# A change to a kernel

A Trainium2 kernel in Tile for eight cores. Each change is traced through the code before it is run; then its result is given, and at the end why.

## The reference

~~~python
import numpy as np
import jax
import jax.numpy as jnp
def _softmax(x, axis=-1):
    return jax.nn.softmax(x, axis=axis)
def _gelu(x):
    return jax.nn.gelu(x, approximate=True)
def _silu(x):
    return jax.nn.silu(x)
def _sigmoid(x):
    return jax.nn.sigmoid(x)
def _layernorm(x, axis=-1, eps=1e-05):
    m = jnp.mean(x, axis=axis, keepdims=True)
    v = jnp.var(x, axis=axis, keepdims=True)
    return (x - m) / jnp.sqrt(v + eps)
def _scatter_add(tgt, idx, src, axis=0):
    return tgt.at[idx].add(src)
def _segment_sum(src, seg, n):
    return jax.ops.segment_sum(src, seg, n)
kernel_name = 'mk_seq_postln_d1_jaxref_r4_e8eba2'
def setup_float32(seed: int=0):
    np.random.seed(seed)
    _w = jnp.asarray
    def _L0_attn_setup():
        import jax, jax.numpy as jnp
        import numpy as np
        B, N, D, BS = (2, 1024, 512, 64)
        def rms_norm(x):
            eps = jnp.asarray(jnp.finfo(x.dtype).eps, x.dtype)
            return x * jax.lax.rsqrt(jnp.mean(x * x, axis=-1, keepdims=True) + eps)
        def la_kernel(q, k, v, bs):
            b, n, d = q.shape
            T = n // bs
            qc = q.reshape(b, T, bs, d).transpose(1, 0, 2, 3)
            kc = k.reshape(b, T, bs, d).transpose(1, 0, 2, 3)
            vc = v.reshape(b, T, bs, d).transpose(1, 0, 2, 3)
            mask = jnp.tril(jnp.ones((bs, bs), q.dtype))
            def step(kv, qkv):
                qt, kt, vt = qkv
                s = jnp.einsum('bid,bjd->bij', qt, kt) * mask
                ot = jnp.einsum('bij,bjd->bid', s, vt) + jnp.einsum('bid,bde->bie', qt, kv)
                kv = kv + jnp.einsum('bjd,bje->bde', kt, vt)
                return (kv, ot)
            kv0 = jnp.zeros((b, d, d), q.dtype)
            _, o = jax.lax.scan(step, kv0, (qc, kc, vc))
            return o.transpose(1, 0, 2, 3).reshape(b, n, d)
        key = jax.random.key(0)
        ks = jax.random.split(key, 6)
        scale = 0.02
        x = jax.random.normal(ks[0], (B, N, D), jnp.float32)
        Wq = jax.random.normal(ks[1], (D, D), jnp.float32) * scale
        Wk = jax.random.normal(ks[2], (D, D), jnp.float32) * scale
        Wv = jax.random.normal(ks[3], (D, D), jnp.float32) * scale
        Wg = jax.random.normal(ks[4], (D, D), jnp.float32) * scale
        Wp = jax.random.normal(ks[5], (D, D), jnp.float32) * scale
        return {'x': x, 'Wq': Wq, 'Wk': Wk, 'Wv': Wv, 'Wg': Wg, 'Wp': Wp}
    _L0_attn_in = _L0_attn_setup()
    def _L0_ffn_setup():
        import jax, jax.numpy as jnp
        import numpy as np
        D_MODEL = 512
        D_EXPERT = 2048
        EPS = 1e-08
        def ternary_quant(w):
            scale = jnp.mean(jnp.abs(w)) + EPS
            q = jnp.clip(jnp.round(w / scale), -1.0, 1.0) * scale
            return w + jax.lax.stop_gradient(q - w)
        key = jax.random.key(0)
        k_x, k_up, k_gate, k_down = jax.random.split(key, 4)
        std_in = 1.0 / np.sqrt(D_MODEL)
        std_exp = 1.0 / np.sqrt(D_EXPERT)
        return {'x': jax.random.normal(k_x, (4, 512, D_MODEL), dtype=jnp.float32), 'W_up': jax.random.normal(k_up, (D_EXPERT, D_MODEL), dtype=jnp.float32) * std_in, 'W_gate': jax.random.normal(k_gate, (D_EXPERT, D_MODEL), dtype=jnp.float32) * std_in, 'W_down': jax.random.normal(k_down, (D_MODEL, D_EXPERT), dtype=jnp.float32) * std_exp}
    _L0_ffn_in = _L0_ffn_setup()
    _d = {'L0_attn_x': _L0_attn_in['x'], 'L0_attn_Wq': _L0_attn_in['Wq'], 'L0_attn_Wk': _L0_attn_in['Wk'], 'L0_attn_Wv': _L0_attn_in['Wv'], 'L0_attn_Wg': _L0_attn_in['Wg'], 'L0_attn_Wp': _L0_attn_in['Wp'], 'L0_ffn_W_up': _L0_ffn_in['W_up'], 'L0_ffn_W_gate': _L0_ffn_in['W_gate'], 'L0_ffn_W_down': _L0_ffn_in['W_down']}
    _x0 = _d['L0_attn_x']
    _d['L0_attn_x'] = jax.random.normal(jax.random.fold_in(jax.random.key(0), 1), (1, 4096, 512), dtype=_x0.dtype)
    del _x0
    return _d
def reference_float32(L0_attn_x, L0_attn_Wq, L0_attn_Wk, L0_attn_Wv, L0_attn_Wg, L0_attn_Wp, L0_ffn_W_up, L0_ffn_W_gate, L0_ffn_W_down):
    def _L0_attn_ref(x, Wq, Wk, Wv, Wg, Wp):
        import jax, jax.numpy as jnp
        import numpy as np
        B, N, D, BS = (2, 1024, 512, 64)
        def rms_norm(x):
            eps = jnp.asarray(jnp.finfo(x.dtype).eps, x.dtype)
            return x * jax.lax.rsqrt(jnp.mean(x * x, axis=-1, keepdims=True) + eps)
        def la_kernel(q, k, v, bs):
            b, n, d = q.shape
            T = n // bs
            qc = q.reshape(b, T, bs, d).transpose(1, 0, 2, 3)
            kc = k.reshape(b, T, bs, d).transpose(1, 0, 2, 3)
            vc = v.reshape(b, T, bs, d).transpose(1, 0, 2, 3)
            mask = jnp.tril(jnp.ones((bs, bs), q.dtype))
            def step(kv, qkv):
                qt, kt, vt = qkv
                s = jnp.einsum('bid,bjd->bij', qt, kt) * mask
                ot = jnp.einsum('bij,bjd->bid', s, vt) + jnp.einsum('bid,bde->bie', qt, kv)
                kv = kv + jnp.einsum('bjd,bje->bde', kt, vt)
                return (kv, ot)
            kv0 = jnp.zeros((b, d, d), q.dtype)
            _, o = jax.lax.scan(step, kv0, (qc, kc, vc))
            return o.transpose(1, 0, 2, 3).reshape(b, n, d)
        xn = rms_norm(x)
        q = jax.nn.silu(jnp.einsum('bnd,od->bno', xn, Wq))
        k = jax.nn.silu(jnp.einsum('bnd,od->bno', xn, Wk))
        v = jax.nn.silu(jnp.einsum('bnd,od->bno', xn, Wv))
        g = jax.nn.sigmoid(jnp.einsum('bnd,od->bno', xn, Wg))
        o = la_kernel(q, k, v, BS) * g
        return jnp.einsum('bnd,od->bno', o, Wp)
    def _L0_ffn_ref(x, W_up, W_gate, W_down):
        import jax, jax.numpy as jnp
        import numpy as np
        D_MODEL = 512
        D_EXPERT = 2048
        EPS = 1e-08
        def ternary_quant(w):
            scale = jnp.mean(jnp.abs(w)) + EPS
            q = jnp.clip(jnp.round(w / scale), -1.0, 1.0) * scale
            return w + jax.lax.stop_gradient(q - w)
        wu = ternary_quant(W_up)
        wg = ternary_quant(W_gate)
        wd = ternary_quant(W_down)
        up = jnp.einsum('bsd,ed->bse', x, wu)
        gate = jnp.einsum('bsd,ed->bse', x, wg)
        hidden = jax.nn.silu(up) * gate
        return jnp.einsum('bse,de->bsd', hidden, wd)
    x = L0_attn_x
    x = _layernorm(x + _L0_attn_ref(x, L0_attn_Wq, L0_attn_Wk, L0_attn_Wv, L0_attn_Wg, L0_attn_Wp), axis=-1)
    x = _layernorm(x + _L0_ffn_ref(x, L0_ffn_W_up, L0_ffn_W_gate, L0_ffn_W_down), axis=-1)
    return x
_drawn_inputs = setup_float32
def setup_float32(seed=0):
    import zlib
    import numpy as np
    out = dict(_drawn_inputs(seed))
    spreads = {}
    factors = {}
    for name, (base, spread) in spreads.items():
        noise = np.random.default_rng([zlib.crc32(name.encode()), seed]).standard_normal(out[name].shape)
        drawn = base * np.exp(spread * noise) if base else spread * noise
        out[name] = jnp.asarray(drawn.astype(out[name].dtype))
    for name, factor in factors.items():
        out[name] = (out[name] * factor).astype(out[name].dtype)
    return out
def setup_inputs():
    return {k: jnp.asarray(v).astype(jnp.bfloat16) for k, v in setup_float32(0).items()}
def reference(**inputs):
    out = reference_float32(**{k: v.astype(jnp.float32) for k, v in inputs.items()})
    return jax.tree.map(lambda v: v.astype(jnp.bfloat16), out)
~~~

## The kernel

This version passes the check below.

~~~python
from contextlib import ExitStack
import concourse.bass as bass
import concourse.tile as tile
from concourse import mybir
from concourse.bass_isa import ReduceOp as RED
from concourse.libnrt import PhysicalAddress, get_dma_mask_from_physical, logical_to_physical_core_id
AF = mybir.ActivationFunctionType
ALU = mybir.AluOpType
AX = mybir.AxisListType
ET = mybir.EngineType
F32 = mybir.dt.float32
BF16 = mybir.dt.bfloat16
I32 = mybir.dt.int32
MESH = ("core_a", "core_b", "hbm")
GROUPS = [list(range(8))]
RMS_EPS = 1.1920928955078125e-07
LN_EPS = 1e-5
Q_EPS = 1e-8
MAGIC = float(0x5F3759DF)
def input_shard_spec():
    return {
        "L0_attn_x": (None, MESH, None),
        "L0_attn_Wg": (("core_a", "core_b"), "hbm"),
        "L0_attn_Wp": (("core_a", "core_b"), "hbm"),
        "L0_ffn_W_up": (MESH, None),
        "L0_ffn_W_gate": (MESH, None),
        "L0_ffn_W_down": (None, MESH),
    }
def kernel(tc, ins, outs):
    nc = tc.nc
    x_d = ins["L0_attn_x"]
    out_d = outs[0]
    P = 128
    H = 256
    with (
        tc.sbuf_pool(name="sb", bufs=1) as sb,
        tc.sbuf_pool(name="wk", bufs=2) as wk,
        tc.psum_pool(name="ptp", bufs=2) as ptp,
        tc.psum_pool(name="pmm", bufs=6) as pmm,
        tc.manual_schedule(engines={ET.PE, ET.Activation, ET.DVE, ET.SP, ET.Pool}),
        ExitStack() as stack,
    ):
        def S(shape, dt, name, tag=None):
            return sb.tile(shape, dt, name=name, tag=tag or name)
        def mm_tile():
            return pmm.tile([P, 512], F32, name="mm")
        def tp_tile():
            return ptp.tile([P, 1024], BF16, name="tp")
        xT = S([P, 4, 512], BF16, "xT")
        wT = {n: S([P, 4, 512], BF16, f"w{n}T") for n in "kvq"}
        gp_nat = S([P, 2, 256], BF16, "gp_nat")
        g_loc = S([P, 264], BF16, "g_loc")
        p_loc = S([P, 256], BF16, "p_loc")
        ugT = S([P, 2, 4, 256], BF16, "ugT")
        dT = S([P, 2, 512], BF16, "dT")
        x_sb = S([P, 4, 512], BF16, "x_sb")
        xv = x_d[0].rearrange("(t p) d -> p t d", p=P)
        nc.sync.dma_start(out=x_sb[:, 0:2, :], in_=xv[:, 0:2, :])
        for c in (0, H):
            nc.sync.dma_start_transpose(out=wT["k"][:, :, c : c + H], in_=ins["L0_attn_Wk"][c : c + H, :])
        nc.sync.dma_start_transpose(out=xT[:, :, H:512], in_=x_d[0][H:512, :])
        nc.sync.dma_start_transpose(out=wT["v"][:, :, 0:H], in_=ins["L0_attn_Wv"][0:H, :])
        nc.sync.dma_start(out=x_sb[:, 2:4, :], in_=xv[:, 2:4, :])
        nc.sync.dma_start_transpose(out=wT["v"][:, :, H:512], in_=ins["L0_attn_Wv"][H:512, :])
        nc.sync.dma_start_transpose(out=wT["q"][:], in_=ins["L0_attn_Wq"][:, :])
        nc.sync.dma_start_transpose(out=ugT[:, 0], in_=ins["L0_ffn_W_up"][:, :])
        nc.sync.dma_start_transpose(out=ugT[:, 1], in_=ins["L0_ffn_W_gate"][:, :])
        nc.sync.dma_start_transpose(out=dT[:], in_=ins["L0_ffn_W_down"][:, :])
        warm = S([P, 512], BF16, "warm")
        nc.vector.memset(warm[:], 0.0)
        tiny = S([P, 1], F32, "tiny")
        nc.vector.memset(tiny[:], 1.0)
        tiny2 = S([P, 1], F32, "tiny2")
        nc.vector.memset(tiny2[:], 1.0)
        eps = S([P, 1], F32, "eps")
        nc.vector.memset(eps[:], LN_EPS)
        eps4 = S([P, 1], F32, "eps4")
        nc.vector.memset(eps4[:], 4.0 * LN_EPS)
        nc.scalar.activation(out=tiny[:], in_=tiny[:], func=AF.Silu)
        ident = S([P, P], BF16, "ident")
        nc.gpsimd.memset(ident[:], 1.0)
        nc.gpsimd.affine_select(out=ident[:], in_=ident[:], compare_op=ALU.is_equal, fill=0.0, base=0, pattern=[[1, P]], channel_multiplier=-1)
        ones = S([P, P], BF16, "ones")
        nc.vector.memset(ones[:], 1.0)
        cmask = S([P, 3 * P], BF16, "cmask")
        g_all = S([P, 8, 264], BF16, "g_all")
        p_all = S([P, 8, 2, P], BF16, "p_all")
        ug_loc = [S([P, 1024], BF16, f"ug_loc{i}") for i in range(2)]
        ug_all = [S([P, 8, 1024], BF16, f"ug_all{i}") for i in range(2)]
        dn_loc = S([P, 1024], BF16, "dn_loc")
        dn_all = S([P, 8, 1024], BF16, "dn_all")
        kv_loc = S([P, 2048], BF16, "kv_loc")
        kv_rcv = S([P, 2048], BF16, "kv_rcv")
        pf_loc = S([P, 2048], BF16, "pf_loc")
        pf_rcv = S([P, 2048], BF16, "pf_rcv")
        o_loc = [S([P, 512], BF16, f"o_loc{t}") for t in range(4)]
        o_rcv = [S([P, 7, 512], BF16, f"o_rcv{t}") for t in range(4)]
        nc.gpsimd.memset(cmask[:], 1.0)
        for b in (0, 2):
            nc.gpsimd.affine_select(out=cmask[:, b * P : (b + 1) * P], in_=cmask[:, b * P : (b + 1) * P], compare_op=ALU.is_ge, fill=0.0, base=0, pattern=[[1, P]], channel_multiplier=-1)
        nc.gpsimd.memset(pf_loc[:, 0:H], 0.0)
        def ln_mv(parts, mv=None):
            if mv is None:
                mv = wk.tile([P, 2], F32, name="mv")[:]
            st = wk.tile([P, len(parts), 6], F32, name="st", tag=f"st{len(parts)}")
            for j, z in enumerate(parts):
                nc.vector.bn_stats(out=st[:, j, :], in_=z)
            nc.vector.bn_aggr(out=mv, in_=st[:].rearrange("p a b -> p (a b)"))
            return mv
        def ln_rstd(mv, e):
            y = wk.tile([P, 1], F32, name="y")
            nc.scalar.activation(out=y[:], in_=mv[:, 1:2], func=AF.Abs_reciprocal_sqrt, bias=e[:])
            return y[:]
        def ln_nmr(mv, y):
            nb = wk.tile([P, 1], F32, name="nb")
            nc.vector.scalar_tensor_tensor(out=nb[:], in0=mv[:, 0:1], scalar=-1.0, in1=y, op0=ALU.mult, op1=ALU.mult)
            return nb
        def ln_dve(out, z, mv, y):
            nc.vector.tensor_scalar(out=out, in0=z, scalar1=mv[:, 0:1], scalar2=y, op0=ALU.subtract, op1=ALU.mult)
        def ln_act(out, z, nb, y):
            nc.scalar.activation(out=out, in_=z, func=AF.Identity, scale=y, bias=nb[:])
        def rsqrt2(y, var, e, t):
            w = wk.tile([P, 2], F32, name="rs_t")
            nc.vector.tensor_scalar(out=t, in0=var, scalar1=e, scalar2=None, op0=ALU.add)
            nc.vector.tensor_scalar(out=y.bitcast(I32), in0=t.bitcast(I32), scalar1=-0.5, scalar2=MAGIC, op0=ALU.mult, op1=ALU.add)
            for _ in range(2):
                nc.vector.tensor_tensor(out=w[:], in0=y, in1=y, op=ALU.mult)
                nc.vector.scalar_tensor_tensor(out=w[:], in0=w[:], scalar=-0.5, in1=t, op0=ALU.mult, op1=ALU.mult)
                nc.vector.scalar_tensor_tensor(out=y, in0=w[:], scalar=1.5, in1=y, op0=ALU.add, op1=ALU.mult)
        def tr4(dst_tile, srcs):
            for i, s in enumerate(srcs):
                nc.tensor.transpose(dst_tile[:, i * P : (i + 1) * P], s, ident[:])
        def evac(eng, out, in_):
            if eng == "a":
                nc.scalar.copy(out=out, in_=in_)
            else:
                nc.vector.tensor_copy(out=out, in_=in_)
        wps = mm_tile()
        def warm_up(n):
            for _ in range(n):
                nc.tensor.matmul(wps[:], lhsT=warm[:, 0:P], rhs=warm[:], start=True, stop=True)
        warm_up(5)
        ss = S([P, 4], F32, "ss")
        msq = S([P, 4], F32, "msq")
        rx = S([P, 4], F32, "rx")
        k_sb = S([P, 4, 512], BF16, "k_sb")
        v_sb = S([P, 4, 512], BF16, "v_sb")
        def x_sq(t):
            junk = wk.tile([P, 512], BF16, name="junk")
            nc.scalar.activation(out=junk[:], in_=x_sb[:, t, :], func=AF.Square, scale=512.0**-0.5, accum_out=ss[:, t : t + 1])
        def x_bn(t):
            st = wk.tile([P, 6], F32, name="st_x")
            mv = wk.tile([P, 2], F32, name="mv_x")
            nc.vector.bn_stats(out=st[:], in_=x_sb[:, t, :])
            nc.vector.bn_aggr(out=mv[:], in_=st[:])
            nc.vector.scalar_tensor_tensor(out=ss[:, t : t + 1], in0=mv[:, 0:1], scalar=mv[:, 0:1], in1=mv[:, 1:2], op0=ALU.mult, op1=ALU.add)
        def x_r(h):
            c = slice(2 * h, 2 * h + 2)
            rsqrt2(rx[:, c], ss[:, c], RMS_EPS, msq[:, c])
        dg = S([P, 512], BF16, "dg")
        rb = S([P, 512], BF16, "rb")
        xnT = S([P, 4, 512], BF16, "xnT")
        def x_rb(h):
            c = slice(h * H, (h + 1) * H)
            for t in (2 * h, 2 * h + 1):
                nc.vector.tensor_scalar(out=dg[:, t * P : (t + 1) * P], in0=ident[:], scalar1=rx[:, t : t + 1], scalar2=None, op0=ALU.mult)
            nc.gpsimd.partition_all_reduce(rb[:, c], dg[:, c], P, RED.add)
        def x_mul(h):
            c = slice(h * H, (h + 1) * H)
            for kd in range(4):
                nc.vector.tensor_tensor(out=xnT[:, kd, c], in0=xT[:, kd, c], in1=rb[:, c], op=ALU.mult)
        def silu(dst, t, ps):
            nc.scalar.activation(out=dst[:, t, :], in_=ps[:], func=AF.Silu, scale=rx[:, t : t + 1])
        def x_tr(t, n):
            for k in range(0, 4, n):
                tp = mm_tile()[:].bitcast(BF16) if t else tp_tile()
                for i in range(n):
                    nc.tensor.transpose(tp[:, i * P : (i + 1) * P], x_sb[:, t, (k + i) * P : (k + i + 1) * P], ident[:])
                nc.vector.tensor_copy(out=xT[:, k : k + n, t * P : (t + 1) * P], in_=tp[:, 0 : n * P].rearrange("p (k n) -> p k n", k=n))
        x_sq(0)
        x_sq(1)
        x_tr(0, 2)
        x_tr(1, 4)
        kp = [mm_tile() for _ in range(4)]
        def proj(nm, ps, t, lo, hi):
            for kd in range(4):
                nc.tensor.matmul(ps[:, lo:hi], lhsT=xT[:, kd, t * P : (t + 1) * P], rhs=wT[nm][:, kd, lo:hi], start=kd == 0, stop=kd == 3)
        for c in (0, H):
            for t in (0, 1):
                proj("k", kp[t], t, c, c + H)
        x_r(0)
        x_rb(0)
        for t in (2, 3):
            proj("k", kp[t], t, 0, 512)
        for t in (0, 1):
            silu(k_sb, t, kp[t])
        for i, n in enumerate("gp"):
            nc.scalar.dma_start(out=gp_nat[:, i, :], in_=ins[f"L0_attn_W{n}"][:, :])
        x_sq(2)
        x_bn(3)
        x_mul(0)
        x_r(1)
        x_rb(1)
        x_mul(1)
        vp = [mm_tile() for _ in range(4)]
        for t, c in ((0, 0), (1, 0), (2, 0), (0, H), (1, H), (3, 0), (2, H), (3, H)):
            proj("v", vp[t], t, c, c + H)
        for t in (0, 1):
            silu(v_sb, t, vp[t])
        for t in (2, 3):
            silu(k_sb, t, kp[t])
        for t in (2, 3):
            silu(v_sb, t, vp[t])
        kT = S([P, 4, 4, P], BF16, "kT", tag="wkT")
        nc.sync.dma_start_transpose(out=kT[:].rearrange("p t k n -> p (t k) n"), in_=k_sb[:].rearrange("p t d -> p (t d)"))
        gtp = tp_tile()
        tr4(gtp, [gp_nat[:, i, k * P : (k + 1) * P] for i in range(2) for k in range(2)])
        kva = S([P, 2048], BF16, "kva")
        def kv_half(h):
            for kd in range(4):
                ps = mm_tile()
                for t in (2 * h, 2 * h + 1):
                    nc.tensor.matmul(ps[:], lhsT=k_sb[:, t, kd * P : (kd + 1) * P], rhs=v_sb[:, t, :], start=t == 2 * h, stop=t == 2 * h + 1)
                sl = slice(kd * 512, (kd + 1) * 512)
                if h == 0:
                    nc.scalar.copy(out=kva[:, sl], in_=ps[:])
                else:
                    nc.vector.tensor_tensor(out=kv_loc[:, sl], in0=ps[:], in1=kva[:, sl], op=ALU.add)
        asum = S([P, 3], F32, "asum")
        junk_w = S([P, 2, 1024], BF16, "junk_w", tag="pf2")
        def abs_sum(i, w, on_act):
            out = asum[:, i : i + 1]
            w = w.rearrange("p a b -> p (a b)")
            if on_act:
                nc.scalar.activation(out=junk_w[:, i - 1], in_=w, func=AF.Abs, accum_out=out)
            else:
                nc.vector.tensor_reduce(out=out, in_=w, axis=AX.X, op=ALU.add, apply_absolute_value=True)
        nc.vector.memset(g_loc[:, 262:264], 0.0)
        nc.vector.tensor_copy(out=g_loc[:, 0:256], in_=gtp[:, 0:256])
        nc.vector.tensor_copy(out=p_loc[:], in_=gtp[:, 256:512])
        cc = stack.enter_context(tc.collective(
            replica_groups=GROUPS,
            shared_outs=[g_all[:], p_all[:], ug_all[0][:], ug_all[1][:], dn_all[:], kv_rcv[:], pf_rcv[:], *[o[:] for o in o_rcv]],
            sems=10,
        ))
        sem = list(cc.sems)
        def bcast(dst, src, s, **kw):
            inc = cc.remote_dma_broadcast_einops(dst, src, remote_sem=sem[s], **kw)
            cc.wait_inc(sem[s], inc, acquire=[dst])
        kv_half(0)
        kv_half(1)
        abs_sum(0, ugT[:, 0], False)
        abs_sum(1, ugT[:, 1], True)
        abs_sum(2, dT[:], True)
        bcast(kv_rcv[:], kv_loc[:], 1, rearrange="R p (S f) -> S p (R f)", sizes={"S": 8})
        nc.vector.tensor_copy(out=g_loc[:, 256:259], in_=asum[:])
        nc.vector.tensor_tensor(out=g_loc[:, 259:262], in0=asum[:], in1=g_loc[:, 256:259], op=ALU.subtract)
        bcast(g_all[:], g_loc[:], 0, repeat="R p f -> S p R f")
        p_inc = cc.remote_dma_broadcast_einops(p_all[:].rearrange("p r k o -> p r (k o)"), p_loc[:], remote_sem=sem[2], repeat="R p f -> S p R f")
        nc.gpsimd.tensor_scalar(out=tiny2[:], in0=tiny2[:], scalar1=1.0, scalar2=None, op0=ALU.mult)
        def tern(eng, dst, src, i):
            pos = wk.tile([P, 4, P], BF16, name="pos", tag=f"pos{eng is nc.gpsimd}")
            neg = wk.tile([P, 4, P], BF16, name="neg", tag=f"neg{eng is nc.gpsimd}")
            eng.tensor_scalar(out=pos[:], in0=src, scalar1=thr[:, i : i + 1], scalar2=None, op0=ALU.is_gt)
            eng.tensor_scalar(out=neg[:], in0=src, scalar1=nthr[:, i : i + 1], scalar2=None, op0=ALU.is_lt)
            eng.tensor_tensor(out=dst, in0=pos[:], in1=neg[:], op=ALU.subtract)
        qT = S([P, 4, 512], BF16, "qT")
        tg = S([P, 4, 512], BF16, "tg")
        def proj_t(i, ot):
            ps = mm_tile()
            for kd in range(4):
                w = wT["q"][:, kd, ot * P : (ot + 1) * P] if i == 0 else g_all[:, 2 * ot + kd // 2, (kd % 2) * P : (kd % 2 + 1) * P]
                nc.tensor.matmul(ps[:], lhsT=w, rhs=xnT[:, kd, :], start=kd == 0, stop=kd == 3)
            if i == 0:
                nc.scalar.activation(out=qT[:, ot, :], in_=ps[:], func=AF.Silu)
            else:
                nc.scalar.activation(out=tg[:, ot, :], in_=ps[:], func=AF.Tanh, scale=0.5)
        for ot in range(4):
            proj_t(0, ot)
        sps = [mm_tile(), mm_tile()]
        for kds in ((0, 1, 2), (3,)):
            for h in range(2):
                b = h * H
                for kd in kds:
                    nc.tensor.matmul(sps[h][:, 0:H], lhsT=kT[:, 2 * h, kd, :], rhs=qT[:, kd, b : b + H], start=kd == 0, stop=False)
                    nc.tensor.matmul(sps[h][:, H : H + P], lhsT=kT[:, 2 * h + 1, kd, :], rhs=qT[:, kd, b + P : b + H], start=False, stop=kd == 3)
        sh1 = S([P, 8, H], BF16, "sh1", tag="og0")
        sh2 = S([P, 8, H], BF16, "sh2", tag="wvT")
        kr = kv_rcv[:].rearrange("p (r f) -> p r f", r=8)
        pl = pf_loc[:].rearrange("p (r f) -> p r f", r=8)
        nc.vector.tensor_copy(out=sh1[:, 0], in_=kr[:, 0])
        nc.vector.tensor_tensor(out=sh1[:, 1:7], in0=kr[:, 1:7], in1=kr[:, 0:6], op=ALU.add)
        nc.vector.tensor_copy(out=pl[:, 1:3], in_=sh1[:, 0:2])
        nc.vector.tensor_tensor(out=sh2[:, 2:7], in0=sh1[:, 2:7], in1=sh1[:, 0:5], op=ALU.add)
        nc.vector.tensor_copy(out=pl[:, 3:5], in_=sh2[:, 2:4])
        nc.vector.tensor_tensor(out=pl[:, 5:6], in0=sh2[:, 4:5], in1=kr[:, 0:1], op=ALU.add)
        nc.vector.tensor_tensor(out=pl[:, 6:7], in0=sh2[:, 5:6], in1=sh1[:, 1:2], op=ALU.add)
        nc.vector.tensor_tensor(out=pl[:, 7:8], in0=sh2[:, 6:7], in1=sh2[:, 2:3], op=ALU.add)
        pf_inc = cc.remote_dma_broadcast_einops(pf_rcv[:], pf_loc[:], remote_sem=sem[2], rearrange="R p (S f) -> S p (R f)", sizes={"S": 8})
        cc.wait_inc(sem[2], p_inc + pf_inc, acquire=[pf_rcv[:], p_all[:]])
        sT = []
        for h in range(2):
            s = S([P, 3 * P], BF16, f"sT{h}")
            nc.vector.tensor_tensor(out=s[:], in0=sps[h][:, 0 : 3 * P], in1=cmask[:], op=ALU.mult)
            sT.append(s)
        for ot in range(3):
            proj_t(1, ot)
        sbp = mm_tile()
        nc.tensor.matmul(sbp[:, 0:48], lhsT=ones[:], rhs=g_all[:, :, 256:262], start=True, stop=True)
        ssw = S([P, 3], F32, "ssw")
        nc.vector.tensor_reduce(out=ssw[:], in_=sbp[:, 0:48].rearrange("p (r h c) -> p c r h", r=8, c=3), axis=AX.XY, op=ALU.add)
        scl = S([P, 3], F32, "scl")
        thr = S([P, 3], F32, "thr")
        nthr = S([P, 3], F32, "nthr")
        sgd = S([P, 1], F32, "sgd")
        nc.vector.tensor_scalar(out=scl[:], in0=ssw[:], scalar1=1.0 / 1048576.0, scalar2=Q_EPS, op0=ALU.mult, op1=ALU.add)
        nc.vector.tensor_scalar(out=thr[:], in0=scl[:], scalar1=0.5, scalar2=None, op0=ALU.mult)
        nc.vector.tensor_scalar(out=nthr[:], in0=scl[:], scalar1=-0.5, scalar2=None, op0=ALU.mult)
        nc.vector.tensor_tensor(out=sgd[:], in0=scl[:, 1:2], in1=scl[:, 2:3], op=ALU.mult)
        def ug_tern(eng, et):
            for i in range(2):
                tern(eng, ug_loc[et][:, i * 512 : (i + 1) * 512].rearrange("p (k e) -> p k e", k=4), ugT[:, i, :, et * P : (et + 1) * P], i)
            bcast(ug_all[et][:], ug_loc[et][:], 3 + et, repeat="R p f -> S p R f")
        ug_tern(nc.vector, 0)
        ug_tern(nc.gpsimd, 1)
        proj_t(1, 3)
        nc.scalar.activation(out=tiny[:], in_=tiny[:], func=AF.Abs_reciprocal_sqrt)
        og = S([P, 4, 512], BF16, "og", tag="kv_loc")
        pf2 = S([P, 2048], BF16, "pf2")
        po = {}
        def pv(h, *prs, e2s=(0, 1)):
            for pr in prs:
                if e2s[0] == 0:
                    po[h, pr] = mm_tile()
                ps = po[h, pr]
                for e2 in e2s:
                    et = 2 * pr + e2
                    c = e2 * H
                    nc.tensor.matmul(ps[:, c : c + H], lhsT=v_sb[:, 2 * h, et * P : (et + 1) * P], rhs=sT[h][:, 0:H], start=e2 == 0, stop=False)
                    nc.tensor.matmul(ps[:, c + P : c + H], lhsT=v_sb[:, 2 * h + 1, et * P : (et + 1) * P], rhs=sT[h][:, H : H + P], start=False, stop=False)
        def inter(h, pr):
            st = (pf_rcv, pf2)[h]
            ps = po[h, pr]
            for e2 in range(2):
                et = 2 * pr + e2
                c = e2 * H
                for kd in range(4):
                    nc.tensor.matmul(ps[:, c : c + H], lhsT=st[:, kd * 512 + et * P : kd * 512 + (et + 1) * P], rhs=qT[:, kd, h * H : (h + 1) * H], start=False, stop=e2 == 1 and kd == 3)
        def gate(h, pr):
            nc.vector.scalar_tensor_tensor(
                out=og[:, 2 * pr : 2 * pr + 2, h * H : (h + 1) * H],
                in0=tg[:, 2 * pr : 2 * pr + 2, h * H : (h + 1) * H],
                scalar=1.0,
                in1=po[h, pr][:].rearrange("p (e n) -> p e n", e=2),
                op0=ALU.add,
                op1=ALU.mult,
            )
        x1 = S([P, 4, 512], BF16, "x1")
        x1T = S([P, 4, 512], BF16, "x1T")
        zp = [None] * 4
        def out_proj(t, *ets):
            if 0 in ets:
                zp[t] = mm_tile()
            for et in ets:
                nc.tensor.matmul(zp[t][:], lhsT=og[:, et, t * P : (t + 1) * P], rhs=p_all[:, et // 2 :: 2, et % 2, :], start=et == 0, stop=et == 3)
        def resid(t, z=None):
            if z is None:
                z = wk.tile([P, 512], F32, name="z")[:]
            nc.vector.scalar_tensor_tensor(out=z, in0=x_sb[:, t, :], scalar=2.0, in1=zp[t][:], op0=ALU.mult, op1=ALU.add)
            return z
        def x1_tr(t, eng):
            tp = tp_tile()
            tr4(tp, [x1[:, t, kd * P : (kd + 1) * P] for kd in range(4)])
            evac(eng, x1T[:, :, t * P : (t + 1) * P], tp[:, 0:512].rearrange("p (k n) -> p k n", k=4))
        pv(0, 0, 1)
        for pr in range(2):
            inter(0, pr)
            gate(0, pr)
            c = slice(0, 512) if pr == 0 else slice(512, 2048)
            nc.vector.tensor_tensor(out=pf2[:, c], in0=pf_rcv[:, c], in1=kva[:, c], op=ALU.add)
        pv(1, 0)
        pv(1, 1, e2s=(0,))
        out_proj(0, 0, 1, 2, 3)
        out_proj(1, 0, 1, 2, 3)
        z0 = resid(0)
        mv0 = ln_mv([z0])
        y0 = ln_rstd(mv0, eps4)
        z1 = resid(1)
        nb0 = ln_nmr(mv0, y0)
        ln_act(x1[:, 0, :], z0, nb0, y0)
        pv(1, 1, e2s=(1,))
        inter(1, 0)
        gate(1, 0)
        mv1 = ln_mv([z1])
        y1 = ln_rstd(mv1, eps4)
        inter(1, 1)
        gate(1, 1)
        nb1 = ln_nmr(mv1, y1)
        ln_act(x1[:, 1, :], z1, nb1, y1)
        x1_tr(0, "d")
        out_proj(2, 0, 1)
        out_proj(3, 0, 1)
        out_proj(2, 2, 3)
        out_proj(3, 2, 3)
        x1_tr(1, "a")
        z23 = S([P, 2, 512], F32, "z23", tag="k_sb")
        mv23 = wk.tile([P, 2, 2], F32, name="mv23")
        y23 = wk.tile([P, 2], F32, name="y23")
        for i in range(2):
            resid(2 + i, z23[:, i])
        for i in range(2):
            ln_mv([z23[:, i]], mv23[:, i])
        nc.scalar.activation(out=y23[:], in_=mv23[:, :, 1], func=AF.Abs_reciprocal_sqrt, bias=eps4[:])
        nc.scalar.activation(out=tiny[:], in_=tiny[:], func=AF.Silu)
        for i in range(2):
            ln_dve(x1[:, 2 + i, :], z23[:, i], mv23[:, i], y23[:, i : i + 1])
        hT = [S([P, 4, 512], BF16, f"hT{i}", tag=n) for i, n in enumerate(("wkT", "wvT", "xT", "xnT"))]
        def ug_tiles(n):
            pu = mm_tile()
            if n <= H:
                return pu[:, 0:n], pu[:, n : 2 * n]
            return pu[:, 0:n], mm_tile()[:, 0:n]
        def ug_mm(pp, j, lo, hi, off=0):
            R, et = j % 8, j // 8
            for i, ps in enumerate(pp):
                for kd in range(4):
                    w = (i * 4 + kd) * P
                    nc.tensor.matmul(ps[:, off : off + hi - lo], lhsT=ug_all[et][:, R, w : w + P], rhs=x1T[:, kd, lo:hi], start=kd == 0, stop=kd == 3)
        def ug_act(pp, j, lo, hi):
            n = hi - lo
            gu, pg = pp
            su = wk.tile([P, 512], BF16, name="su")
            nc.scalar.activation(out=su[:, 0:n], in_=gu, func=AF.Silu, scale=scl[:, 0:1])
            nc.vector.scalar_tensor_tensor(out=hT[j // 4][:, j % 4, lo:hi], in0=pg, scalar=sgd[:], in1=su[:, 0:n], op0=ALU.mult, op1=ALU.mult)
        def up_gate(j, lo, hi):
            pp = ug_tiles(hi - lo)
            ug_mm(pp, j, lo, hi)
            ug_act(pp, j, lo, hi)
        NA = 8
        def a_blk(i, k, g):
            return hT[2 * (1 - k) + g][:, :, i * P : (i + 1) * P]
        def b_blk(k, n):
            c = (1 - k) * 512 + n * H
            return dn_all[:, :, c : c + H]
        A_SUM = [(7, (0, 1), (1, 1), ALU.subtract), (5, (0, 0), (0, 1), ALU.add), (1, (0, 0), (1, 1), ALU.add), (2, (1, 0), (1, 1), ALU.add), (6, (1, 0), (0, 0), ALU.subtract)]
        B_SUM = [(3, (0, 1), (1, 1), ALU.subtract), (4, (1, 0), (0, 0), ALU.subtract), (1, (0, 0), (1, 1), ALU.add), (7, (1, 0), (1, 1), ALU.add), (6, (0, 0), (0, 1), ALU.add)]
        sap = [S([P, 2, 8, P], BF16, f"sa{i}", tag=n) for i, n in enumerate(("k_sb", "x_sb", "pf_loc"))]
        sa = {r[0]: sap[i // 2][:, i % 2] for i, r in enumerate(A_SUM)}
        sbm = {r[0]: S([P, 8, H], BF16, f"sb{r[0]}", tag=n) for r, n in zip(B_SUM, ("qT", "tg", "v_sb", "kva", "pf2"))}
        def a_sum(i):
            m, p, q, op = A_SUM[i]
            for g in range(2):
                nc.vector.tensor_tensor(out=sa[m][:, 4 * g : 4 * g + 4], in0=a_blk(*p, g), in1=a_blk(*q, g), op=op)
        def b_sum(i):
            m, p, q, op = B_SUM[i]
            nc.vector.tensor_tensor(out=sbm[m][:], in0=b_blk(*p), in1=b_blk(*q), op=op)
        def st_a(m, k):
            if m in (3, 4):
                return a_blk(0 if m == 3 else 1, 0 if m == 3 else 1, k // 4)[:, k % 4, :]
            return sa[m][:, k]
        def st_b(m, k):
            if m in (2, 5):
                return b_blk(0 if m == 2 else 1, 0 if m == 2 else 1)[:, k, :]
            return sbm[m][:, k, :]
        pp = [ug_tiles(H), ug_tiles(H)]
        for c in (0, P):
            for j in (0, 1):
                ug_mm(pp[j], j, c, c + P, c)
        for j in (0, 1):
            ug_act(pp[j], j, 0, H)
        for j in range(2, NA - 1):
            up_gate(j, 0, H)
        x1_tr(2, "d")
        x1_tr(3, "a")
        up_gate(NA - 1, 0, H)
        for et in range(2):
            tern(nc.vector, dn_loc[:, et * 512 : (et + 1) * 512].rearrange("p (k e) -> p k e", k=4), dT[:, et].rearrange("p (k e) -> p k e", k=4), 2)
        bcast(dn_all[:], dn_loc[:], 5, repeat="R p f -> S p R f")
        for j in range(NA, 16):
            up_gate(j, 0, 512)
            if 10 <= j < 15:
                b_sum(j - 10)
        for j in range(NA):
            up_gate(j, H, 512)
            if j < 5:
                a_sum(j)
        def down(ps, t, lo, hi, first):
            for n, j in enumerate(range(16)):
                R, et = j % 8, j // 8
                nc.tensor.matmul(ps, lhsT=hT[j // 4][:, j % 4, t * P : (t + 1) * P], rhs=dn_all[:, R, et * 512 + lo : et * 512 + hi], start=first and n == 0, stop=n == 15)
        nc.scalar.activation(out=tiny[:], in_=tiny[:], func=AF.Abs_reciprocal_sqrt)
        def strassen(m):
            ps = mm_tile()
            for k in range(8):
                nc.tensor.matmul(ps[:, 0:H], lhsT=st_a(m, k), rhs=st_b(m, k), start=k == 0, stop=k == 7)
            return ps[:, 0:H]
        ov = out_d[0].rearrange("(r t p) d -> t p r d", r=8, p=P)
        def send(t):
            s = sem[6 + t]
            for arm in tc.SwitchCoreId([ET.Pool, ET.SP], n=512):
                rank = arm.logical % 8
                phys = [logical_to_physical_core_id(arm.logical - rank + r, node_id_4=arm.node_id_4, trn_type="TRN2") for r in range(8)]
                masks = [get_dma_mask_from_physical(phys[r], phys[0]) for r in range(8)]
                if rank == 0:
                    nc.sync.dma_start(out=ov[t][:, 0, :], in_=o_loc[t][:])
                    cc.wait_inc(s, sum(m.bit_count() for m in masks[1:]), acquire=[o_rcv[t][:]])
                    nc.sync.dma_start(out=ov[t][:, 1:8, :], in_=o_rcv[t][:])
                else:
                    to = PhysicalAddress.from_phys(phys[0], node_id=arm.node_id_4)
                    cc.remote_dma(o_rcv[t][:, rank - 1, :], o_loc[t][:], remote_sem=s, pid=to.pnc, routing_id=to.rid, dma_engine_mask=masks[rank])
        za = wk.tile([P, 512], F32, name="z")
        zb = wk.tile([P, 512], F32, name="z")
        za1, za2, zb1, zb2 = za[:, 0:H], za[:, H:512], zb[:, 0:H], zb[:, H:512]
        def acc(out, a, b, op=ALU.add):
            nc.vector.tensor_tensor(out=out, in0=a, in1=b, op=op)
        def finish(t, z):
            mv = ln_mv([z])
            y = ln_rstd(mv, eps)
            ln_dve(o_loc[t][:], z, mv, y)
            send(t)
        m = strassen(3)
        acc(za2, x1[:, 0, H:512], m)
        acc(zb2, x1[:, 1, H:512], m)
        m = strassen(4)
        acc(za1, x1[:, 0, 0:H], m)
        acc(zb1, x1[:, 1, 0:H], m)
        m = strassen(5)
        acc(za1, za1, m, ALU.subtract)
        acc(za2, za2, m)
        m = strassen(1)
        acc(za1, za1, m)
        acc(zb2, zb2, m)
        m = strassen(7)
        acc(za1, za1, m)
        finish(0, za[:])
        m = strassen(2)
        acc(zb1, zb1, m)
        acc(zb2, zb2, m, ALU.subtract)
        m = strassen(6)
        acc(zb2, zb2, m)
        finish(1, zb[:])
        ps = mm_tile()
        down(ps[:], 2, 0, 512, True)
        z = wk.tile([P, 512], F32, name="z")
        acc(z[:], ps[:], x1[:, 2, :])
        finish(2, z[:])
        C = 384
        zc = wk.tile([P, C], F32, name="zc")
        ps = mm_tile()
        down(ps[:, 0:C], 3, 0, C, True)
        acc(zc[:], ps[:, 0:C], x1[:, 3, 0:C])
        ps = mm_tile()
        nc.tensor.matmul(ps[:, 0 : 512 - C], lhsT=ident[:], rhs=x1[:, 3, C:512], start=True, stop=False)
        down(ps[:, 0 : 512 - C], 3, C, 512, False)
        mv = ln_mv([zc[:], ps[:, 0 : 512 - C]])
        zd = wk.tile([P, 512 - C], F32, name="zd")
        nc.vector.tensor_scalar(out=zd[:], in0=ps[:, 0 : 512 - C], scalar1=mv[:, 0:1], scalar2=None, op0=ALU.subtract)
        y = ln_rstd(mv, eps)
        nc.scalar.activation(out=o_loc[3][:, C:512], in_=zd[:], func=AF.Copy, scale=y)
        ln_dve(o_loc[3][:, 0:C], zc[:], mv, y)
        send(3)
~~~

## The check

Each version is built for the chip and then run in the instruction-level simulator with its race detector on. The run must end, and the outputs must be finite and agree with the reference within bounds. A version can fail by a data race, a semaphore race, a deadlock, NaN or inf, wrong values, a read of memory that it has not written, or a refusal by the build. The simulator fills memory that was never written with NaN and refuses most reads of bytes that still belong to an earlier tile. Tile gives a tile its slot at its first write; tiles of one tag take their slots in the order in which the code first writes them, while other ready work may be reordered; a deadlock over slots is found when the kernel is built. The race detector takes semaphore waits and drains, with what follows from them, as order. Queue order serves between TensorE's matmuls and transposes, except in the row-tile case below; on another engine it does not order a compute instruction's write after an earlier compute instruction's read, whatever the distance. It also counts as data races, when nothing orders them, two engines on one PSUM bank and 32-partition quadrant, reads included; two matmuls from different row tiles of one tiling mode into one bank and quadrant; and two Pool instructions in which different Q7 cores both read or both write the same 16 partitions, the cores being counted from each operand's start partition. A wait on an engine's compute instruction covers its earlier compute instructions. Most reads of SBUF or PSUM bytes last written under another tensor's name are refused, padding included.

## Change 1, to the kernel above

~~~diff
--- before.py
+++ after.py
@@ -323,6 +323,9 @@
             bcast(ug_all[et][:], ug_loc[et][:], 3 + et, repeat="R p f -> S p R f")
         ug_tern(nc.vector, 0)
         ug_tern(nc.gpsimd, 1)
+        for et in range(2):
+            tern(nc.gpsimd, dn_loc[:, et * 512 : (et + 1) * 512].rearrange("p (k e) -> p k e", k=4), dT[:, et].rearrange("p (k e) -> p k e", k=4), 2)
+        bcast(dn_all[:], dn_loc[:], 5, repeat="R p f -> S p R f")
         proj_t(1, 3)
         nc.scalar.activation(out=tiny[:], in_=tiny[:], func=AF.Abs_reciprocal_sqrt)
         og = S([P, 4, 512], BF16, "og", tag="kv_loc")
@@ -437,6 +440,75 @@
             ug_mm(pp, j, lo, hi)
             ug_act(pp, j, lo, hi)
         NA = 8
+        def acc(out, a, b, op=ALU.add):
+            nc.vector.tensor_tensor(out=out, in0=a, in1=b, op=op)
+        PAIRS = ((9, 10), (12, 13))
+        wsum = [S([P, 4, 2, 2, P], BF16, f"ws{i}", tag=n) for i, n in enumerate(("x_sb", "wqT"))]
+        xsum = S([P, 4, 2, H], BF16, "xsum", tag="qT")
+        def w_blk(pi, r, k):
+            j = PAIRS[pi][r]
+            return ug_all[j // 8][:, j % 8, :].rearrange("p (i k e) -> p i k e", i=2, k=4)[:, :, 2 * k : 2 * k + 2, :]
+        def x_blk(k, h):
+            return x1T[:, 2 * k : 2 * k + 2, h * H : (h + 1) * H]
+        def w_sums(eng, pi):
+            s = [wsum[pi][:, n] for n in range(4)]
+            eng.tensor_tensor(out=s[0], in0=w_blk(pi, 1, 0), in1=w_blk(pi, 1, 1), op=ALU.add)
+            eng.tensor_tensor(out=s[1], in0=s[0], in1=w_blk(pi, 0, 0), op=ALU.subtract)
+            eng.tensor_tensor(out=s[2], in0=w_blk(pi, 0, 0), in1=w_blk(pi, 1, 0), op=ALU.subtract)
+            eng.tensor_tensor(out=s[3], in0=w_blk(pi, 0, 1), in1=s[1], op=ALU.subtract)
+        def x_sums():
+            t = [xsum[:, n] for n in range(4)]
+            acc(t[0], x_blk(0, 1), x_blk(0, 0), ALU.subtract)
+            acc(t[1], x_blk(1, 1), t[0], ALU.subtract)
+            acc(t[2], x_blk(1, 1), x_blk(0, 1), ALU.subtract)
+            acc(t[3], t[1], x_blk(1, 0), ALU.subtract)
+        def pair(pi, j):
+            def prod(m):
+                ps = mm_tile()
+                a = {1: w_blk(pi, 0, 0), 2: w_blk(pi, 0, 1), 3: wsum[pi][:, 3], 4: w_blk(pi, 1, 1), 5: wsum[pi][:, 0], 6: wsum[pi][:, 1], 7: wsum[pi][:, 2]}[m]
+                b = {1: x_blk(0, 0), 2: x_blk(1, 0), 3: x_blk(1, 1), 4: xsum[:, 3], 5: xsum[:, 0], 6: xsum[:, 1], 7: xsum[:, 2]}[m]
+                for i in range(2):
+                    for k in range(2):
+                        nc.tensor.matmul(ps[:, i * H : (i + 1) * H], lhsT=a[:, i, k, :], rhs=b[:, k, :], start=k == 0, stop=k == 1)
+                return ps[:]
+            def out_a(c):
+                su = wk.tile([P, 512], BF16, name="su")
+                nc.scalar.activation(out=su[:, 0:H], in_=c[:, 0:H], func=AF.Silu, scale=scl[:, 0:1])
+                return su
+            def out_v(r, h, c, su):
+                j = PAIRS[pi][r]
+                nc.vector.scalar_tensor_tensor(out=hT[j // 4][:, j % 4, h * H : (h + 1) * H], in0=c[:, H:512], scalar=sgd[:], in1=su[:, 0:H], op0=ALU.mult, op1=ALU.mult)
+            uu = S([P, 2, 512], F32, f"uu{pi}", tag=("kv_loc", "pf_loc")[pi])
+            cx = S([P, 2, 512], F32, f"cx{pi}", tag=("og0", "k_sb")[pi])
+            u2, u3, c11, c22 = uu[:, 0], uu[:, 1], cx[:, 0], cx[:, 1]
+            s1 = wk.tile([P, 512], F32, name="z")[:]
+            p1 = prod(1)
+            nc.scalar.copy(out=s1, in_=p1)
+            p2 = prod(2)
+            acc(c11, s1, p2)
+            s00 = out_a(c11)
+            p6 = prod(6)
+            acc(u2, s1, p6)
+            p5 = prod(5)
+            out_v(0, 0, c11, s00)
+            c12 = s1
+            acc(c12, u2, p5)
+            pp = ug_tiles(512)
+            ug_mm(pp, j, 0, 512)
+            p7 = prod(7)
+            p4 = prod(4)
+            p3 = prod(3)
+            ug_act(pp, j, 0, 512)
+            acc(u3, u2, p7)
+            acc(c22, u3, p5)
+            s11 = out_a(c22)
+            acc(u3, u3, p4, ALU.subtract)
+            s10 = out_a(u3)
+            out_v(1, 1, c22, s11)
+            acc(c12, c12, p3)
+            s01 = out_a(c12)
+            out_v(1, 0, u3, s10)
+            out_v(0, 1, c12, s01)
         def a_blk(i, k, g):
             return hT[2 * (1 - k) + g][:, :, i * P : (i + 1) * P]
         def b_blk(k, n):
@@ -444,16 +516,16 @@
             return dn_all[:, :, c : c + H]
         A_SUM = [(7, (0, 1), (1, 1), ALU.subtract), (5, (0, 0), (0, 1), ALU.add), (1, (0, 0), (1, 1), ALU.add), (2, (1, 0), (1, 1), ALU.add), (6, (1, 0), (0, 0), ALU.subtract)]
         B_SUM = [(3, (0, 1), (1, 1), ALU.subtract), (4, (1, 0), (0, 0), ALU.subtract), (1, (0, 0), (1, 1), ALU.add), (7, (1, 0), (1, 1), ALU.add), (6, (0, 0), (0, 1), ALU.add)]
-        sap = [S([P, 2, 8, P], BF16, f"sa{i}", tag=n) for i, n in enumerate(("k_sb", "x_sb", "pf_loc"))]
-        sa = {r[0]: sap[i // 2][:, i % 2] for i, r in enumerate(A_SUM)}
-        sbm = {r[0]: S([P, 8, H], BF16, f"sb{r[0]}", tag=n) for r, n in zip(B_SUM, ("qT", "tg", "v_sb", "kva", "pf2"))}
+        sa = {}
+        sbm = {}
         def a_sum(i):
             m, p, q, op = A_SUM[i]
             for g in range(2):
                 nc.vector.tensor_tensor(out=sa[m][:, 4 * g : 4 * g + 4], in0=a_blk(*p, g), in1=a_blk(*q, g), op=op)
-        def b_sum(i):
+        def b_sum(eng, i):
             m, p, q, op = B_SUM[i]
-            nc.vector.tensor_tensor(out=sbm[m][:], in0=b_blk(*p), in1=b_blk(*q), op=op)
+            sbm[m] = S([P, 8, H], BF16, f"sb{m}", tag=("tg", "v_sb", "kva", "pf2", "qT")[i])
+            eng.tensor_tensor(out=sbm[m][:], in0=b_blk(*p), in1=b_blk(*q), op=op)
         def st_a(m, k):
             if m in (3, 4):
                 return a_blk(0 if m == 3 else 1, 0 if m == 3 else 1, k // 4)[:, k % 4, :]
@@ -473,13 +545,17 @@
         x1_tr(2, "d")
         x1_tr(3, "a")
         up_gate(NA - 1, 0, H)
-        for et in range(2):
-            tern(nc.vector, dn_loc[:, et * 512 : (et + 1) * 512].rearrange("p (k e) -> p k e", k=4), dT[:, et].rearrange("p (k e) -> p k e", k=4), 2)
-        bcast(dn_all[:], dn_loc[:], 5, repeat="R p f -> S p R f")
-        for j in range(NA, 16):
-            up_gate(j, 0, 512)
-            if 10 <= j < 15:
-                b_sum(j - 10)
+        for pi in range(2):
+            w_sums(nc.gpsimd, pi)
+        x_sums()
+        up_gate(8, 0, 512)
+        pair(0, 11)
+        pair(1, 14)
+        up_gate(15, 0, 512)
+        for i in range(5):
+            b_sum(nc.gpsimd, i)
+        sap = [S([P, 2, 8, P], BF16, f"sa{i}", tag=n) for i, n in enumerate(("k_sb", "x_sb", "pf_loc"))]
+        sa.update({r[0]: sap[i // 2][:, i % 2] for i, r in enumerate(A_SUM)})
         for j in range(NA):
             up_gate(j, H, 512)
             if j < 5:
@@ -511,8 +587,6 @@
         za = wk.tile([P, 512], F32, name="z")
         zb = wk.tile([P, 512], F32, name="z")
         za1, za2, zb1, zb2 = za[:, 0:H], za[:, H:512], zb[:, 0:H], zb[:, H:512]
-        def acc(out, a, b, op=ALU.add):
-            nc.vector.tensor_tensor(out=out, in0=a, in1=b, op=op)
         def finish(t, z):
             mv = ln_mv([z])
             y = ln_rstd(mv, eps)
~~~

### Trace

1. Hunks in diff order.
 - After `ug_tern(nc.gpsimd, 1)`: the ternarisation of `dT` moves here, from DVE to Pool, with its `bcast(dn_all…)` on `sem[5]`.
 - After `NA = 8`: `acc` moves up. New `wsum` (tags `x_sb`, `wqT`), `xsum` (tag `qT`), `w_sums`, `x_sums`, and `pair` with `uu` (tags `kv_loc`, `pf_loc`), `cx` (tags `og0`, `k_sb`), `s1` (wk `z`), seven `mm` products and one ordinary tile j.
 - `sap`/`sbm` creation becomes late; `b_sum` takes an engine and tags in the order `tg, v_sb, kva, pf2, qT`.
 - The j = 8..15 loop becomes `up_gate(8)`, `pair(0, 11)`, `pair(1, 14)`, `up_gate(15)`, with `w_sums` and `b_sum` on Pool.
 - The later `acc` definition is removed.

2. Moved `dn` block. Its inputs are `dT`, loaded at the start, and `thr[:, 2:3]`, `nthr[:, 2:3]`, written on DVE above `ug_tern`. The Pool operands are all SBUF, and the op forms match those of `ug_tern(nc.gpsimd, 1)`. Pos/neg are [P,4,128] under the existing `posTrue`/`negTrue` tags, two slots. The two trips fill bytes 0:512 and 512:1024 elements of `dn_loc`, so the broadcast reads a fully written tile. Every partition is handled by its own Q7 core, starting at 0, so no cross-core pair arises.

3. Can the early broadcast land in live bytes on a peer, or confuse a semaphore? `dn_all` has its own tag, is listed in `shared_outs`, and had no earlier occupant. `sem[5]` has only this increment and this wait; sends use 6..9. Every core runs the same code and sends `dn_loc` before waiting, so no circular wait between cores follows. The removed block carried only that same wait, which moved along with it.

4. Sizes of re-tagged tiles. `wsum` is 4·2·2·128 = 2048 bf16 = 4096 B; `x_sb` and `wqT` are 4·512 bf16 = 4096 B. `xsum` is 4·2·256 = 2048 bf16 in `qT`, 4096 B. `uu` and `cx` are 2·512 fp32 = 4096 B, against `kv_loc`, `pf_loc`, `og0` (8·256 bf16) and `k_sb`, each 4096 B. No tag grows, and no new tag appears.

5. Old occupants. `x_sb` is last read by `resid(3)`; `wT["q"]` by `proj_t(0, 3)`; `qT` by `inter(1, 1)`; `og` by `out_proj(3, 2, 3)`; `sh1` by the prefix sums; `z23` by `ln_dve`. All precede the new first writes in code. `pf_loc` is last read by its remote DMA, a read of the named tile that Tile's release has to cover, just as `og` after `kv_loc`.
 Later occupants: `sap` takes `k_sb`, `x_sb`, `pf_loc` after `cx1`, `ws0`, `uu1`; `sb6` takes `qT` after `xsum`. The tile calls and first writes agree in order, including because `sap` is now created after the pairs.

6. Is any slot order circular? Pool runs `w_sums(0)`, `w_sums(1)`, then `b_sum` 0..4. `b_sum(4)` waits for `xsum`, whose last readers are the matmuls of `pair(1)`. Those need `ws1`, written by Pool earlier. `a_sum(0)` on DVE waits for `cx1`, whose readers are earlier on DVE and ACT. No edge points back.

7. Tile addressing. For pair 0, r = 0: j = 9, so `ug_all[1][:, 1, :]`, split as i=2, k=4, e=128; k-half 1 takes kd 2..3. `ug_mm` uses offset `(i * 4 + kd) * P`, the same layout. Pool operands are [P,2,2,128], whose last two dims are contiguous. `pair` covers 9, 10 and 11, then 12, 13 and 14; with 8 and 15, each of 8..15 is made once, into `hT[2]` and `hT[3]`.

8. Algebra. With A = W blocks and B = x1T blocks: S1=A21+A22, S2=S1−A11, S3=A11−A21, S4=A12−S2; T1=B12−B11, T2=B22−T1, T3=B22−B12, T4=T2−B21.
 The code's `p1..p7` are A11B11, A12B21, S4B22, A22T4, S1T1, S2T2, S3T3. Then `c11` = P1+P2, `u2` = P1+P6, `c12` = u2+P5+P3, `u3` = u2+P7, `c22` = u3+P5, and finally `u3`−P4 is C21. These are Winograd's identities, with every sign right. `out_v(1, 0, u3, s10)` and `out_v(0, 1, c12, s01)` place them correctly.

9. Rounding. W entries are −1, 0, 1, so the S sums stay within ±4, exact in bf16. The T sums round to bf16, each by at most 2^-9 relative, affecting four of sixteen tiles; products and U sums are fp32. The resulting error looks like a fraction of a percent of the hidden values, small after the residual and layernorm.

10. Do the two groups in one product bank clash? `prod` runs i = 0, k = 0,1 to the end, then i = 1 with `start=k == 0`. The Trainium skill's PSUM page says such a start clears bits over the bank but not data. Columns 0:256 take no further accumulation, so their sum survives.

11. PSUM slots, six in `pmm`. First writes in a pair: p1, p2, p6, p5, pu, pg fill six. p7 needs p1, freed by the ACT copy (and nothing else reads p1). p4 needs p2, freed by `acc(c11…)`; p3 needs p6, freed by `acc(u2…)`. p5 is held past `ug_act` until `acc(c22, u3, p5)`, which needs p7, already issued on PE ahead of any next tile. The following pair's p1 can wait there safely.

12. `su` slots, two. s00 is read by `out_v(0, 0…)`, then `ug_act` takes one. s11 and s10 fill both; s01 waits for `out_v(1, 1, c22, s11)`, which DVE runs before `acc(c12, c12, p3)`. No cycle. `z` holds one `s1` per pair, and its overwrite as `c12` follows both reads of `s1` on DVE; Tile tracks that hazard on the tile.

13. Operand legality. Each `acc` reads at most one PSUM tensor; `out_v` reads two SBUF tensors, both from partition 0. No Pool operand is PSUM: `w_sums` and `b_sum` use SBUF only. ACT and DVE do not share a product bank at one time: p1 alone goes to ACT, the rest to DVE.

14. Unwritten reads. `x_sums` needs all of `x1T`; `x1_tr(3, "a")` precedes it. All four planes of `wsum` and `xsum`, and both of `uu` and `cx`, are written before reading. `sap[2]` plane 1 is unwritten and unread. `acc` is defined before `x_sums`, and `sa`/`sbm` are filled before `strassen`.

15. Weighing. No fault was found. The riskiest new access is `uu1` in the slot of `pf_loc`, which a remote DMA had read; it rests on Tile's release of that tile after its accessors, with the unprinted collective helper inside it. The next is p5, held long, closed by `acc(c22, u3, p5)` depending only on earlier PE work. The forecast is that the version will pass.

Verdict before the run: it passes the check (chance of passing: 80 in 100).

### Result

The version passed the check.

## Why change 1 passed

A near version gave wrong values:

~~~text
AssertionError: relative error 8.362886e-02 > 2e-2
assert 0.08362885946535996 < 0.02
~~~

From that version to this one:

~~~diff
--- before.py
+++ after.py
@@ -503,5 +503,5 @@
             acc(c22, u3, p5)
             s11 = out_a(c22)
-            acc(u3, u3, p4)
+            acc(u3, u3, p4, ALU.subtract)
             s10 = out_a(u3)
             out_v(1, 1, c22, s11)
~~~

The new `pair` makes four output blocks from seven products. It most easily breaks in the sign and destination of each product, because no build rule, race rule or written-memory check sees a wrong sign.

From the code: `s[0]` is A21+A22, `s[1]` subtracts A11, `s[2]` is A11−A21 and `s[3]` is A12 minus `s[1]`. The `x_sums` operands follow the same scheme, with t[3] = T2−B21. Expanding the products shows that u2+P7 exceeds A21·B11+A22·B21 by exactly P4 = A22·T4. The line `acc(u3, u3, p4, ALU.subtract)` therefore gives C21.

The near version has `acc(u3, u3, p4)`, and `acc` defaults to `ALU.add`. Its C21 is off by 2·P4 in both the up and gate columns, which `out_a(u3)` and `out_v(1, 0, u3, s10)` carry into `hT` for j = 10 and 13, tokens 0:256. The values are finite and ordered, so only the comparison sees them: relative error 8.362886e-02 against 2e-2. The deciding rule is algebra on the code; the message confirms it.

On a chip. No chip run of this version is shown, and a pass in the simulator leaves that open.

The trace in hindsight. The forecast was right. Step 8 decided it: it expands the scheme and requires "`u3`−P4 is C21", the very sign the near version lost.

Step 9 is false in "each by at most 2^-9 relative": bf16 has 8 significant bits, so rounding to nearest errs by up to 2^-8, and T4 carries three such roundings in a chain. Its closing estimate of a fraction of a percent was a guess; the pass shows only that the total stays within the check's bounds.

Step 15 put the greatest risk on `uu1` in the slot of `pf_loc` and left it on the unprinted collective helper. The pass settles that doubt for the checker. The slot walks of steps 11 and 12 recount correctly.

To carry over. When a block product is rewritten with fewer multiplications, expand every output block from the coded sums and check each sign and destination, including the default `op` of the helper: a wrong sign builds and runs, and only the comparison shows it.
